# A change to a kernel

A Trainium2 kernel in raw Bass. Each change is traced through the code before it is run; then its result is given, and at the end why.

## The inputs

From the reference program:

~~~python
kernel_name = 'mk_seq_preln_d2_jaxref_r8_0a0efd'
~~~

The reference program's inputs, by name, type and shape:

~~~text
L0_attn_x: float32 [8, 256, 128]
L0_attn_qkv_w: float32 [384, 128]
L0_attn_qkv_b: float32 [384]
L0_attn_out_w: float32 [128, 128]
L0_attn_out_b: float32 [128]
L0_attn_decay_alpha: float32 [16]
L0_ffn_weight: float32 [128, 128]
L0_ffn_aux_weight1: float32 [128, 128]
L0_ffn_aux_weight2: float32 [128, 128]
L0_ffn_bias: float32 [128]
L1_attn_W_q: float32 [128, 128]
L1_attn_W_k: float32 [128, 128]
L1_attn_W_v: float32 [128, 128]
L1_attn_W_o: float32 [128, 128]
L1_attn_W_down_kv: float32 [128, 32]
L1_attn_W_up_k: float32 [32, 128]
L1_attn_W_up_v: float32 [32, 128]
L1_ffn_k0: bool [256, 512]
L1_ffn_k1: bool [512, 512]
L1_ffn_k2: bool [512, 128]
L1_ffn_s0: float32 []
L1_ffn_s1: float32 []
L1_ffn_s2: float32 []
~~~

## The kernel

This version passes the check below. Parts that the changes do not touch are left out, as marked.

~~~python
from contextlib import ExitStack
import concourse.bass as bass
from concourse import mybir
F32 = mybir.dt.float32
F16 = mybir.dt.float16
I32 = mybir.dt.int32
U32 = mybir.dt.uint32
U8 = mybir.dt.uint8
ACT = mybir.ActivationFunctionType
ALU = mybir.AluOpType
P = 128
B, T, D = 8, 256, 128
H, HD = 16, 8
ITEMS = 2 * B
QT = T // P
HALF = H // 2
FEAT = 512
EPS = 1e-5
LAMBDA = 0.01
M_QK = M_V = M_ACC = M_ATT = M_PROJ = M_OUT = 1
M_XN = M_FT = M_F0 = 0
M_MAX = (1, 0)
M_HID = (0, 0, 0, 1)
ROW_MAX = 96
ROW_POS = 97
K_SCORE, K_DIAG, K_OFF = 96, 97, 101
RING = 8
NEG_BIG = -3.0e38
ONE_ONE = 0x3C003C00
SCALE = (HD ** -0.5, D ** -0.5)
ORDER = [HALF * r + 2 * j + e for r in range(2) for e in range(2) for j in range(4)]
def layer_of(item):
    return item // B
def pairs(items):
    return items + max(0, items - B)
def build(nc, a):
    with ExitStack() as ctx:
        program(nc, ctx, a)
def program(nc, ctx, a):
    def sb(name, shape, dt=F32):
        return ctx.enter_context(nc.sbuf_tensor(name, shape, dt))
    def sem(name):
        return ctx.enter_context(nc.semaphore(name))
    def need(eng, semaphore, value):
        if value > 0:
            eng.wait_ge(semaphore, value)
# ... lines 47 to 69 left out
    ones_row = sb("ones_row", [1, P])
    eps_c = sb("eps_c", [P, QT])
    mhalf = sb("mhalf", [P, QT])
    al = sb("al", [P, H + 1])
    al_tmp = sb("al_tmp", [P, 4, H + 1])
    toe_i = sb("toe_i", [P, 3 * P], I32)
    toe = sb("toe", [P, 3 * P])
# ... lines 77 to 93 left out
    stack = sb("stack", [P, 2, 4, H, T], F16)
    vpad = sb("vpad", [P, 2, QT, H, 32])
    probs = sb("probs", [P, RING, QT, T])
# ... lines 97 to 99 left out
    parts = sb("parts", [P, 2, 4, T], F16)
    stats = sb("stats", [P, QT, 6])
    mv = sb("mv", [P, QT, 2])
    vpe = sb("vpe", [P, QT])
    rstd = sb("rstd", [P, QT])
    xn = sb("xn", [P, QT, D])
    xn_t = sb("xn_t", [P, 2, T])
    mx = sb("mx", [P, 2 * H])
    negmax = sb("negmax", [2 * HALF, 2, P], F16)
# ... lines 109 to 111 left out
    att_t = sb("att_t", [P, T])
    fstats = sb("fstats", [P, QT, 6])
    fmv = sb("fmv", [P, QT, 2])
    fvpe = sb("fvpe", [P, QT])
    frstd = sb("frstd", [P, QT])
    fxn = sb("fxn", [P, QT, D])
    fxn_t = sb("fxn_t", [P, T])
# ... lines 119 to 124 left out
    bank = [ctx.enter_context(nc.psum_tensor(f"bank{i}", [P, 512], F32)) for i in range(8)]
    ps_score, ps_main, ps_alt, ps_acc, ps_m = bank[0:2], bank[2:4], bank[4], bank[5], bank[6:8]
    def dram(name, shape):
        return nc.dram_tensor(name, shape, F16, kind="Internal").ap()
# ... lines 129 to 144 left out
    iota_ready = sem("iota_ready")
    const_ready = sem("const_ready")
    stack_zero = sem("stack_zero")
    stack_clear = sem("stack_clear")
    vpad_zero = sem("vpad_zero")
    w0_ps = sem("w0_ps")
    w0_sb = sem("w0_sb")
# ... lines 152 to 164 left out
    pos_loaded = sem("pos_loaded")
# ... lines 166 to 170 left out
    ln_stats = sem("ln_stats")
    ln_rstd = sem("ln_rstd")
    ln_xn = sem("ln_xn")
    xnt_ps = sem("xnt_ps")
    xnt_sb = sem("xnt_sb")
# ... lines 176 to 189 left out
    maxt_sb = sem("maxt_sb")
# ... lines 191 to 195 left out
    pv_done = sem("pv_done")
# ... lines 197 to 201 left out
    attt_sb = sem("attt_sb")
    proj_ps = sem("proj_ps")
    x_biased = sem("x_biased")
    x_attended = sem("x_attended")
    f_stats = sem("f_stats")
    f_rstd = sem("f_rstd")
    f_xn = sem("f_xn")
    ft_ps = sem("ft_ps")
# ... lines 210 to 213 left out
    f_lo = sem("f_lo")
    h_ps = sem("h_ps")
    h_sb = sem("h_sb")
    h_lo = sem("h_lo")
# ... lines 218 to 220 left out
    def x_item(item):
        b = item % B
        return x_sb[:, b * QT:(b + 1) * QT, :]
    proj = ((w0_t[:, 0, :], w0_t[:, 1, :], w0_t[:, 2, :], w0_t[:, 3, :]),
            (w1_raw[:, 0, :], w_eff[:, 0, :], w_eff[:, 1, :], w1_raw[:, 3, :]))
    def max_loads(groups):
        return 16 * groups + 16 * max(0, groups - 2 * B)
    def pe_weights(pe, step):
        if step == 0:
            pe.wait_ge(wkv_ready, 1)
            pe.transpose(ps_alt[:, 0:D], wkv[:, :], ident[:, :])
            pe.transpose(ps_alt[:, D:2 * D], ffn0_raw[:, 0, :], ident[:, :])
            mm = pe.matmul(ps_alt[0:1, 2 * D:3 * D], bias0_cols[:, 2:3], w0_t[:, 3, :], start=True, stop=True)
        elif step == 1:
            pe.wait_ge(wp_sb, 1)
            pe.matmul(ps_acc[0:32, 0:D], down_raw[:, :], wt2[:, 0, :], start=True, stop=True)
            pe.matmul(ps_acc[:, D:2 * D], ffn0_raw[:, 1, :], wt2[:, 1, :], start=True, stop=True)
            pe.wait_ge(brow_ready, 1)
            mm = pe.matmul(ps_acc[:, 2 * D:3 * D], ones_row[:, :], bias_row[:, :], start=True, stop=True)
        else:
            pe.wait_ge(wp_sb, 2)
            pe.matmul(ps_alt[:, 0:D], down_t[:, :], up_raw[:, 0, :], start=True, stop=True)
            pe.matmul(ps_alt[:, D:2 * D], down_t[:, :], up_raw[:, 1, :], start=True, stop=True)
            mm = pe.matmul(ps_alt[:, 2 * D:3 * D], wa_t[:, :], ffn0_raw[:, 2, :], start=True, stop=True)
        mm.then_inc(wp_ps, 1)
# ... lines 246 to 256 left out
    m_last = [None, None]
    def m_free(pe, m):
        if m_last[m] is not None:
            pe.wait_ge(*m_last[m])
    def pe_scores(pe, it, s):
        h, par = ORDER[s], it % 2
# ... lines 263 to 269 left out
    def pe_logits(pe, it, s):
        h, par = ORDER[s], it % 2
        c = 16 * it + s
        if s % HALF == 0:
            pe.wait_ge(max_loaded, max_loads(2 * it + s // HALF + 1))
            if layer_of(it):
                pe.wait_ge(ld_u[par][s // HALF], 96 * ((it - B) // 2 + 1))
        need(pe, probs_ready, c - 1)
        main = ps_main[s % 2]
        def key(v, rows, t):
            return stack[0:rows, par, v, h, t * P:(t + 1) * P]
        def query(v, rows, lo, hi):
            return stack[0:rows, par, v, h, lo:hi]
        if layer_of(it) == 0:
            if c == 0:
                pe.wait_ge(pos_loaded, 64)
                pe.wait_ge(al_id_ready, 1)
            for t in range(QT):
                o = 1 - t
                d0, f0 = t * T + t * P, t * T + o * P
                pe.matmul(main[:, d0:d0 + P], key(1, K_DIAG, t), query(0, K_DIAG, t * P, t * P + P), start=True, stop=False)
                pe.matmul(main[:, d0:d0 + P], dist16[:, :], al_id[:, 0, h, :], start=False, stop=False)
                pe.matmul(main[:, d0:d0 + P], dist16[:, :], al_id[:, 1, h, :], start=False, stop=True)
                mm = pe.matmul(main[:, f0:f0 + P], key(1, K_OFF, t), query(0, K_OFF, o * P, o * P + P), start=True, stop=True)
        else:
            pe.matmul(main[:, 0:T], key(1, K_DIAG, 0), query(0, K_DIAG, 0, T), start=True, stop=True)
            pe.matmul(main[:, T:2 * T], key(3, K_DIAG, 1), query(2, K_DIAG, 0, T), start=True, stop=True)
            need(pe, chosen, c - 16 * B)
            pe.matmul(ps_alt[:, 0:P], key(3, K_DIAG, 0), query(2, K_DIAG, 0, P), start=True, stop=True)
            mm = pe.matmul(ps_alt[:, P:2 * P], key(1, K_DIAG, 1), query(0, K_DIAG, P, T), start=True, stop=True)
        mm.then_inc(logits_ps, 1)
    def pe_pv(pe, it, g):
        need(pe, probs_ready, 16 * it + 4 * g + 4)
        if g == 0:
            need(pe, acc_ready, it)
            pe.wait_ge(v_sb, it + 1)
        r, e = g // 2, g % 2
        for t in range(QT):
            for j in range(4):
                mm = pe.matmul(ps_acc[32 * j:32 * j + 32, r * T:(r + 1) * T],
                               vpad[:, it % 2, t, HALF * r + 2 * j + e, :], probs[:, (4 * g + j) % RING, t, :],
                               start=(e == 0 and t == 0), stop=(e == 1 and t == 1))
        mm.then_inc(pv_done, 1)
    def pe_max_t(pe, it, half):
        pe.wait_ge(max_ready, 16 * it + 8 * half + 8)
        m = M_MAX[half]
        m_free(pe, m)
        pe.transpose(ps_m[m][0:16, 0:P], mx[:, 16 * half:16 * half + 16], ident[:, :]).then_inc(maxt_ps, 1)
        m_last[m] = (maxt_sb, 2 * it + half + 1)
    def pe_transpose_pair(pe, m, src):
        for t in range(QT):
            mm = pe.transpose(ps_m[m][:, t * P:(t + 1) * P], src[:, t, :], ident[:, :])
        return mm
    def pe_hidden(pe, it, g):
        m = M_HID[g]
        n1 = it - B
        if g == 0:
            pe.wait_ge(f_lo, n1 + 1)
        if g == 2:
            pe.wait_ge(h_lo, 4 * n1 + 2)
        m_free(pe, m)
        for j in range(2):
            k0 = (2 * (g % 2) + j) * P
            terms = [(w_ff0[:, k0:k0 + P], fx16[:, p, :]) for p in range(2)] if g < 2 else \
                    [(w_ff1[:, k, k0:k0 + P], fh[:, 0, p, k, :]) for k in range(4) for p in range(2)]
            for n, (w, v) in enumerate(terms):
                mm = pe.matmul(ps_m[m][:, j * T:(j + 1) * T], w, v, start=(n == 0), stop=(n == len(terms) - 1))
        mm.then_inc(h_ps, 1)
        m_last[m] = (h_sb, 4 * n1 + g + 1)
    def pe_iteration(pe, i):
        for s in range(H):
            if has(i):
                pe_scores(pe, i, s)
            if has(i - 1):
                pe_logits(pe, i - 1, s)
            if s == 0 and has(i - 1):
                pe_max_t(pe, i - 1, 1)
            if s % 4 == 1 and s > 1 and has(i - 1):
                pe_pv(pe, i - 1, s // 4 - 1)
            if s == 1 and has(i - 2):
                pe_pv(pe, i - 2, 3)
            if s == 1 and has(i + 1):
                pe.wait_ge(xnt_sb, i + 2)
                m_free(pe, M_QK)
                for w in range(2):
# ... lines 355 to 367 left out
                m_free(pe, M_FT)
                pe_transpose_pair(pe, M_FT, fxn).then_inc(ft_ps, 1)
                m_last[M_FT] = (ft_sb, i - 2)
            if s == 5 and has(i - 2):
                pe.wait_ge(acc_ready, i - 1)
                m_free(pe, M_ACC)
                for blk in range(4):
# ... lines 375 to 383 left out
                    mm = pe.matmul(out, ones_row[:, :], bf_row[:, :], start=False, stop=True)
                mm.then_inc(f0_ps, 1)
                m_last[M_F0] = (f0_tanh, i - 2)
            if s in (8, 10) and has(i - 3) and layer_of(i - 3) == 1:
                pe_hidden(pe, i - 3, (s - 8) // 2)
            if s == 7 and has(i - 2):
                pe.wait_ge(att_ready, i - 1)
                m_free(pe, M_ATT)
                pe_transpose_pair(pe, M_ATT, att).then_inc(attt_ps, 1)
                m_last[M_ATT] = (attt_sb, i - 1)
            if s == 9 and has(i):
                pe_max_t(pe, i, 0)
            if s == 11 and has(i - 2):
                pe.wait_ge(attt_sb, i - 1)
                m_free(pe, M_PROJ)
                for t in range(QT):
                    mm = pe.matmul(ps_m[M_PROJ][:, t * D:(t + 1) * D], att_t[:, t * P:(t + 1) * P],
                                   proj[layer_of(i - 2)][3], start=True, stop=True)
                mm.then_inc(proj_ps, 1)
                m_last[M_PROJ] = (x_attended, i - 1)
            if s == 12 and has(i + 2):
                pe.wait_ge(ln_xn, i + 3)
                m_free(pe, M_XN)
                pe_transpose_pair(pe, M_XN, xn).then_inc(xnt_ps, 1)
                m_last[M_XN] = (xnt_sb, i + 3)
            if s == 13 and has(i - 4) and layer_of(i - 4) == 1:
                pe.wait_ge(h_lo, 4 * (i - 3 - B))
                m_free(pe, M_OUT)
                for t in range(QT):
                    for n, (k, p) in enumerate([(k, p) for k in range(4) for p in range(2)]):
                        mm = pe.matmul(ps_m[M_OUT][:, t * D:(t + 1) * D], fh[:, 1, p, k, t * P:(t + 1) * P],
                                       w_ff2[:, k, :], start=(n == 0), stop=(n == 7))
                mm.then_inc(h2_ps, 1)
                m_last[M_OUT] = (out_ready, i - 3 - B)
            if s in (14, 15) and has(i - 3) and layer_of(i - 3) == 1:
                pe_hidden(pe, i - 3, s - 12)
            if i == 0 and s in (4, 6, 8):
                pe_weights(pe, s // 2 - 2)
    def dve_stats(dve, it, x, st, semaphore):
        for t in range(QT):
            dve.bn_stats(st[:, t, :], x[:, t, :]).then_inc(semaphore, 1)
    def dve_mean(dve, it, st, m, semaphore):
        dve.wait_ge(semaphore, 4 * it + 2)
        for t in range(QT):
            dve.bn_aggr(m[:, t, :], st[:, t, :]).then_inc(semaphore, 1)
    def dve_iteration(dve, i):
        for s in range(H):
# ... lines 431 to 454 left out
                    dve_mean(dve, f, fstats, fmv, f_stats)
            if has(i + 1):
                n = i + 1
                if s == 4:
                    if layer_of(n) == 0:
                        dve.wait_ge(qk_out, n + 1)
                    else:
                        dve.wait_ge(xf_scaled, 2 * (n - B) + 1)
                    need(dve, bounced, 48 * pairs(n))
                    dve.tensor_copy(parts[:, 0, 0:2, :], xf[:, 0:2, :]).then_inc(hi_ready, 1)
                if s == 7 and layer_of(n) == 1:
                    dve.wait_ge(xf_scaled, 2 * (n - B) + 2)
                    dve.tensor_copy(parts[:, 0, 2:4, :], xf[:, 2:4, :]).then_inc(hi_ready, 1)
            if has(i - 2):
                m = i - 2
                if s == 5:
                    dve.wait_ge(acct_ps, m + 1)
                    den = ps_m[M_ACC][:, :].rearrange("p (b j c) -> p b j c", b=4, c=16)
                    dve.reciprocal(rden[:, :, :], den[:, :, :, HD]).then_inc(rden_ready, 1)
# ... lines 474 to 478 left out
                        tt = dve.tensor_tensor(att[:, t, :].rearrange("p (r j c) -> p r j c", r=2, c=HD), num, rd,
                                               ALU.mult)
                    tt.then_inc(att_ready, 1)
                if s == 12:
                    dve.wait_ge(proj_ps, m + 1)
                    if layer_of(m) == 0:
                        dve.wait_ge(x_biased, m + 1)
                    dve.tensor_tensor(x_item(m), ps_m[M_PROJ][:, 0:T].rearrange("p (t d) -> p t d", t=QT), x_item(m),
                                      ALU.add).then_inc(x_attended, 1)
            if s == 14 and has(i - 4) and layer_of(i - 4) == 1:
                b = i - 4 - B
                dve.wait_ge(h2_ps, b + 1)
                if b >= 2:
# ... lines 492 to 494 left out
                                         op0=ALU.mult, op1=ALU.add).then_inc(out_ready, 1)
            if has(i + 2):
                n = i + 2
                if s == 7:
                    if n == 0:
                        dve.wait_ge(ld_x0, 16)
                    elif n == 1:
                        dve.wait_ge(ld_x, 16)
                    elif layer_of(n) == 1:
                        dve.wait_ge(x_ffn0, n - B + 1)
                    dve_stats(dve, n, x_item(n), stats, ln_stats)
                if s == 8:
                    need(dve, ln_xn, n)
                    dve_mean(dve, n, stats, mv, ln_stats)
            if i == 0 and s == 5:
# ... lines 510 to 512 left out
    def max_store(eng, it, half):
        eng.wait_ge(maxt_sb, 2 * it + half + 1)
        need(eng, max_loaded, max_loads(2 * it + half + 1 - 4))
        eng.dma_start(dmax[it % 2][half].rearrange("h (t q) -> (h t) q", t=QT), negmax[:, half, :]).then_inc(max_stored, 16)
    def max_load(eng, it, half):
        eng.wait_ge(max_stored, 16 * (2 * it + half + 1))
        for v in range(1 + layer_of(it)):
            eng.dma_start(stack[ROW_MAX:ROW_MAX + 1, it % 2, 2 * v, HALF * half:HALF * (half + 1), :],
                          dmax[it % 2][half:half + 1]).then_inc(max_loaded, 16)
    def act_max(act, it, half):
        act.wait_ge(maxt_ps, 2 * it + half + 1)
        need(act, max_stored, 16 * (2 * it + half - 1))
        act.activation(negmax[:, half, :], ps_m[M_MAX[half]][0:16, 0:P], ACT.Copy, scale=-1.0).then_inc(maxt_sb, 1)
    def act_hidden(act, it, g):
        n = 4 * (it - B) + g
        act.wait_ge(h_ps, n + 1)
        if g == 0:
            act.wait_ge(s2_ready, 1)
        need(act, h_lo, n - 1)
        if g in (0, 1):
            need(act, h_ps, 4 * (it - B))
        else:
            need(act, h2_ps, it - B)
        l = g // 2
        act.activation(fh[:, l, 0, 2 * (g % 2):2 * (g % 2) + 2, :],
                       ps_m[M_HID[g]][:, :].rearrange("p (k c) -> p k c", k=2), ACT.Relu,
                       scale=s2_cols[:, l:l + 1])
        act.activation(fr[:, g % 2, :], ps_m[M_HID[g]][:, :], ACT.Relu,
                       scale=s2_cols[:, l:l + 1]).then_inc(h_sb, 1)
    def act_iteration(act, i):
        for s in range(H):
            if has(i - 1):
                c = 16 * (i - 1) + s
# ... lines 546 to 553 left out
            if s == 0 and has(i - 1):
                act_max(act, i - 1, 1)
                max_store(act, i - 1, 1)
            if s == 0 and has(i - 4) and layer_of(i - 4) == 1:
                act_hidden(act, i - 4, 3)
            if s == 2 and has(i + 1):
                n = i + 1
                act.wait_ge(qk_ps, n + 1)
                if layer_of(n) == 0:
# ... lines 563 to 571 left out
                                   ACT.Copy).then_inc(qk_out, 1)
            if s == 2 and has(i - 1):
                max_load(act, i - 1, 1)
            if s == 2 and has(i - 2):
                act.wait_ge(pv_done, 4 * (i - 1))
                need(act, acct_ps, i - 2)
                act.activation(acc_sb[:, :], ps_acc[:, :], ACT.Copy).then_inc(acc_ready, 1)
# ... lines 579 to 585 left out
                for e in range(2):
                    cp = act.activation(dst[:, :, e, e, 0:HD], src[:, :, e, :], ACT.Copy)
                cp.then_inc(v_sb, 1)
            if s == 6 and has(i - 3):
                f = i - 3
                act.wait_ge(ft_ps, f + 1)
                if layer_of(f) == 0:
# ... lines 593 to 597 left out
                    need(act, h_ps, 4 * (f - B) - 2)
                    act.activation(fx16[:, 0, :], ps_m[M_FT][:, 0:T], ACT.Copy)
                act.activation(fxn_t[:, :], ps_m[M_FT][:, 0:T], ACT.Copy).then_inc(ft_sb, 1)
            if s == 8 and has(i - 2):
                act.wait_ge(attt_ps, i - 1)
                need(act, proj_ps, i - 2)
                act.activation(att_t[:, :], ps_m[M_ATT][:, 0:T], ACT.Copy).then_inc(attt_sb, 1)
# ... lines 605 to 607 left out
                act.activation(fth[:, :], ps_m[M_F0][:, 0:T], ACT.Tanh).then_inc(f0_tanh, 1)
            if s in (9, 11) and has(i - 3) and layer_of(i - 3) == 1:
                act_hidden(act, i - 3, (s - 9) // 2)
            if s == 10 and has(i):
                act_max(act, i, 0)
                max_store(act, i, 0)
            if s == 12 and has(i):
                max_load(act, i, 0)
            if s == 13 and has(i + 2):
                act.wait_ge(xnt_ps, i + 3)
                need(act, v_ps, i + 1)
                act.activation(xn_t[:, i % 2, :], ps_m[M_XN][:, 0:T], ACT.Copy).then_inc(xnt_sb, 1)
# ... lines 620 to 629 left out
                    cp = act.activation(al_id[:, p, h, :], ident[:, :], ACT.Copy, scale=alf[:, p, h:h + 1])
                if s == H - 1:
                    cp.then_inc(al_id_ready, 1)
    def pool_norm(pool, it, m, v, r, out, st_sem, r_sem, xn_sem, out_sem):
        pool.wait_ge(st_sem, 4 * (it + 1))
        need(pool, xn_sem, it)
        pool.tensor_tensor(v[:, :], m[:, :, 1], eps_c[:, :], ALU.add).then_inc(r_sem, 1)
        pool.wait_ge(r_sem, 2 * it + 1)
        pool.tensor_tensor(r[:, :], v[:, :], mhalf[:, :], ALU.pow).then_inc(r_sem, 1)
        pool.wait_ge(r_sem, 2 * it + 2)
        need(pool, out_sem, it)
        for t in range(QT):
            ts = pool.tensor_scalar(out[:, t, :], x_item(it)[:, t, :], m[:, t, 0:1], r[:, t:t + 1],
                                    ALU.subtract, ALU.mult)
        ts.then_inc(xn_sem, 1)
    def pool_low(pool, k, v):
        pool.wait_ge(hi_ready, k + 1)
        pool.tensor_tensor(parts[:, 1, v:v + 2, :], xf[:, v:v + 2, :], parts[:, 0, v:v + 2, :],
                           ALU.subtract).then_inc(lo_ready, 1)
    def pool_scale(pool, n, form):
        if form == 0:
            pool.wait_ge(qk_out, n + 1)
            if n == B:
                pool.wait_ge(tab1_ready, 1)
                pool.wait_ge(lo_ready, B)
        pool.tensor_tensor(xf[:, 2 * form:2 * form + 2, :], qk_sb[:, :, :], rowscale[:, 2 * form:2 * form + 2, :],
                           ALU.mult).then_inc(xf_scaled, 1)
    def pool_hidden(pool, it, g):
        n = 4 * (it - B) + g
        pool.wait_ge(h_sb, n + 1)
        l, k = g // 2, 2 * (g % 2)
        pool.tensor_tensor(fh[:, l, 1, k:k + 2, :], fr[:, g % 2, :].rearrange("p (k c) -> p k c", k=2),
                           fh[:, l, 0, k:k + 2, :], ALU.subtract).then_inc(h_lo, 1)
    def pool_norm_attention(pool, it):
        pool_norm(pool, it, mv, vpe, rstd, xn, ln_stats, ln_rstd, ln_xn, xnt_ps)
    def pool_bias(pool, it):
        if it == 0:
            pool.wait_ge(wp_sb, 2)
        pool.wait_ge(ln_xn, it + 1)
        pool.tensor_tensor(x_item(it), x_item(it), bias_bc[:, :].unsqueeze(1).to_broadcast([P, QT, D]),
                           ALU.add).then_inc(x_biased, 1)
    def pool_iteration(pool, i):
        f, n = i - 3, i + 1
        if has(f):
            pool_norm(pool, f, fmv, fvpe, frstd, fxn, f_stats, f_rstd, f_xn, ft_ps)
        if has(n):
            if layer_of(n) == 0:
                pool_low(pool, n, 0)
            else:
                pool_scale(pool, n, 0)
                pool_scale(pool, n, 1)
                pool_low(pool, pairs(n), 0)
        if has(i - 4) and layer_of(i - 4) == 1:
            pool_hidden(pool, i - 4, 3)
        if has(f) and layer_of(f) == 1:
            pool.wait_ge(ft_sb, f + 1)
            pool.tensor_tensor(fx16[:, 1, :], fxn_t[:, :], fx16[:, 0, :], ALU.subtract).then_inc(f_lo, 1)
        if has(n) and layer_of(n) == 1:
            pool_low(pool, pairs(n) + 1, 2)
        if has(i + 2):
            pool_norm_attention(pool, i + 2)
        if has(f) and layer_of(f) == 0:
            pool.wait_ge(f0_tanh, f + 1)
            pool.tensor_tensor(x_item(f), x_item(f), fth[:, :].rearrange("p (t d) -> p t d", t=QT),
                               ALU.add).then_inc(x_ffn0, 1)
        if has(f) and layer_of(f) == 1:
            pool_hidden(pool, f, 0)
            pool_hidden(pool, f, 1)
        if i == 0:
            pool_bias(pool, 0)
            pool_bias(pool, 1)
        if 2 <= i + 2 < B:
            pool_bias(pool, i + 2)
        if has(f) and layer_of(f) == 1:
            pool_hidden(pool, f, 2)
# ... lines 705 to 707 left out
        par = n % 2
        for half in range(2):
# ... lines 710 to 714 left out
    def sp_stack(sp, n, form, half):
        par = n % 2
        hs = slice(HALF * half, HALF * (half + 1))
        done = (ld_u if form else ld_l)[par][half]
        need(sp, logits_ps, 16 * (n - 2) + 8 * (half + 1))
        if form == 1 and n == B:
            sp.wait_ge(stack_clear, 4)
        for rep in range(2):
            sp.dma_start(stack[16 * rep:16 * rep + 16, par, 2 * form, hs, :],
                         dq[par][form, hs].rearrange("h p d t -> (p d) h t")).then_inc(done, 16)
# ... lines 725 to 747 left out
    def has(item):
        return 0 <= item < ITEMS
    LAST = ITEMS + 4
    block = ctx.enter_context(nc.Block())
    @block.sync
    def _(sp):
        sp.dma_start(x_sb[:, 0:QT, :], x_d[:, 0:QT, :]).then_inc(ld_x0, 16)
        sp.dma_start(w0_raw[:, 0:3, :], a["L0_attn_qkv_w"].rearrange("(n p) d -> p n d", p=P)).then_inc(ld_w0, 16)
        sp.dma_start(w0_raw[:, 3, :], a["L0_attn_out_w"]).then_inc(ld_w0, 16)
        sp.dma_start(bias0_rows[:, :], a["L0_attn_qkv_b"].rearrange("(n p) -> n p", p=P)).then_inc(ld_w0, 16)
        sp.wait_ge(al_zero, 1)
        sp.dma_start(al[:, 0:H], a["L0_attn_decay_alpha"].partition_broadcast(P)).then_inc(ld_alpha, 16)
        sp.dma_start(al[0:H, H:H + 1], a["L0_attn_decay_alpha"].rearrange("(h o) -> h o", o=1)).then_inc(ld_alpha, 16)
        sp.dma_start(x_sb[:, QT:, :], x_d[:, QT:, :]).then_inc(ld_x, 16)
        for n, name in enumerate(("L1_attn_W_q", "L1_attn_W_k", "L1_attn_W_v", "L1_attn_W_o")):
            sp.dma_start(w1_raw[:, n, :], a[name]).then_inc(ld_w1, 16)
        for n, name in enumerate(("L0_ffn_weight", "L0_ffn_aux_weight1", "L0_ffn_aux_weight2")):
            sp.dma_start(ffn0_raw[:, n, :], a[name]).then_inc(ld_w1, 16)
        sp.dma_start(down_raw[:, :], a["L1_attn_W_down_kv"]).then_inc(ld_w1, 16)
        sp.dma_start(up_raw[:, 0, :], a["L1_attn_W_up_k"]).then_inc(ld_w1, 16)
        sp.dma_start(up_raw[:, 1, :], a["L1_attn_W_up_v"]).then_inc(ld_w1, 16)
        sp_iteration(sp, -2)
        sp_iteration(sp, -1)
        for i in range(LAST):
            sp_iteration(sp, i)
        for p in range(2):
            sp.wait_ge(out_stored[p], 16 * B // 2)
    @block.gpsimd
    def _(pool):
        pool.memset(al[:, :], 0.0).then_inc(al_zero, 1)
        pool.memset(ident[:, :], 0.0).then_inc(id_ready, 1)
        pool.wait_ge(id_ready, 1)
        pool.affine_select(out=ident[:, :], in_=ident[:, :], compare_op=ALU.not_equal, fill=1.0, base=0,
                           pattern=[[-1, P]], channel_multiplier=1).then_inc(id_ready, 1)
        pool.iota(toe_i[:, :], [[-1, 3 * P]], base=P, channel_multiplier=1).then_inc(iota_ready, 1)
        pool.iota(cen_i[:, :], [[1, T]], base=-P, channel_multiplier=0).then_inc(iota_ready, 1)
        pool.memset(eps_c[:, :], EPS)
        pool.memset(mhalf[:, :], -0.5)
        pool.memset(ones_row[:, :], 1.0).then_inc(const_ready, 1)
        pool.wait_ge(const_ready, 1)
        pool_norm_attention(pool, 0)
        def clear(par, v, count):
            pool.memset(stack[0:ROW_MAX, par, v:v + 2, :, :].rearrange("p a h t -> p (a h t)").bitcast(U32),
                        0).then_inc(stack_zero, 1)
            pool.wait_ge(stack_zero, count)
            pool.memset(stack[ROW_MAX:P, par, v:v + 2, :, :].rearrange("p a h t -> p (a h t)").bitcast(U32),
                        ONE_ONE).then_inc(stack_clear, 1)
            pool.wait_ge(stack_clear, count)
        clear(0, 0, 1)
        pool.dma_start(bo_row[:, :], a["L0_attn_out_b"].rearrange("(o n) -> o n", o=1)).then_inc(ld_bias, 16)
        pool.dma_start(bf_row[:, :], a["L0_ffn_bias"].rearrange("(o n) -> o n", o=1)).then_inc(ld_bias, 16)
        pool.memset(vpad[:, :, :, :, :], 0.0).then_inc(vpad_zero, 1)
        pool.wait_ge(vpad_zero, 1)
        for e in range(2):
            ms = pool.memset(vpad[:, :, :, :, :].rearrange("p a t (g e) c -> p (a t g) e c", e=2)
                             [:, :, e, 16 * e + HD:16 * e + HD + 1], 1.0)
        ms.then_inc(const_ready, 1)
        pool_iteration(pool, -1)
        clear(1, 0, 2)
        pool.wait_ge(pos_ready, 1)
        pool.dma_start(dpos.rearrange("n h t -> h n t"), upos16[:, :, :]).then_inc(pos_stored, 16)
        pool.wait_ge(pos_stored, 16)
        for par in range(2):
            pool.dma_start(stack[ROW_POS:ROW_POS + 2, par, 0, :, :], dpos).then_inc(pos_loaded, 16)
            pool.dma_start(stack[ROW_POS + 2:ROW_POS + 4, par, 1, :, :], dpos).then_inc(pos_loaded, 16)
        for i in range(LAST):
            pool_iteration(pool, i)
            if 2 <= i < 4:
                clear(i - 2, 2, i + 1)
    @block.vector
    def _(dve):
        done = [0]
        def step(ins):
            done[0] += 1
            ins.then_inc(dve_setup, 1)
            dve.wait_ge(dve_setup, done[0])
# ... lines 824 to 880 left out
    def _(act):
        act.wait_ge(w0_ps, 1)
        act.activation(bias0_cols[:, :], ps_m[1][:, 0:3], ACT.Copy)
        act.activation(w0_t[:, :, :].rearrange("p n d -> p (n d)"), ps_m[0][:, :], ACT.Copy).then_inc(w0_sb, 1)
        act_iteration(act, -2)
        act.wait_ge(al_abs, 1)
        act.activation(al_tmp[:, 2, :], al_tmp[:, 1, :], ACT.Exp, scale=-1.0).then_inc(softplus, 1)
        act.wait_ge(softplus, 1)
        act.activation(al_tmp[:, 3, :], al_tmp[:, 2, :], ACT.Ln, bias=1.0).then_inc(softplus, 1)
        act_iteration(act, -1)
        for i in range(LAST):
            act_iteration(act, i)
            if i == 2:
                act.wait_ge(toe_min_ready, 1)
                act.activation(ratio[:, :], toe_min[:, :], ACT.Exp, scale=2 * LAMBDA)
                for v, sign in enumerate((-1, 1, 1, -1)):
                    ex = act.activation(rowscale[:, v, :], cen[:, :], ACT.Exp, scale=sign * LAMBDA)
                ex.then_inc(tab1_exp, 1)
                for n in range(3):
                    act.dma_start(s_cols[:, n:n + 1], a[f"L1_ffn_s{n}"].partition_broadcast(P)).then_inc(ld_s, 16)
                act.dma_start(bool_raw[:, 0:2 * FEAT].rearrange("p (n f) -> p n f", n=2),
                              a["L1_ffn_k0"].rearrange("(n p) f -> p n f", p=P)).then_inc(ld_bool, 16)
                act.dma_start(bool_raw[:, 2 * FEAT:6 * FEAT].rearrange("p (n f) -> p n f", n=4),
                              a["L1_ffn_k1"].rearrange("(n p) f -> p n f", p=P)).then_inc(ld_bool, 16)
                act.dma_start(bool_raw[:, 6 * FEAT:6 * FEAT + 4 * D].rearrange("p (n f) -> p n f", n=4),
                              a["L1_ffn_k2"].rearrange("(n p) f -> p n f", p=P)).then_inc(ld_bool, 16)
    @block.tensor
    def _(pe):
        pe.wait_ge(ld_w0, 48)
        pe.wait_ge(id_ready, 2)
        for n in range(4):
            pe.transpose(ps_m[0][:, n * D:(n + 1) * D], w0_raw[:, n, :], ident[:, :])
        pe.transpose(ps_m[1][:, 0:3], bias0_rows[:, :], ident[0:3, 0:3]).then_inc(w0_ps, 1)
        m_last[0] = m_last[1] = (w0_sb, 1)
        pe_iteration(pe, -2)
        pe_iteration(pe, -1)
        for i in range(LAST):
            pe_iteration(pe, i)
            if i == 0:
                pe.wait_ge(wp_sb, 3)
                pe.wait_ge(ld_bias, 32)
            if i == B + 2:
                pe.wait_ge(wff_ready, 7)
_INS = ['L0_attn_x', 'L0_attn_qkv_w', 'L0_attn_qkv_b', 'L0_attn_out_w', 'L0_attn_out_b', 'L0_attn_decay_alpha',
# ... lines 925 to 927 left out
def kernel(**inputs):
# ... lines 929 to 934 left out
    for name in _INS:
# ... lines 936 to 939 left out
        aps[name] = nc.dram_tensor(f"in_{name}_dram", v.shape, _mybir.dt.from_np(v.dtype), kind="ExternalInput").ap()
    aps["out"] = nc.dram_tensor("out_0_dram", (8, 256, 128), _mybir.dt.float32, kind="ExternalOutput").ap()
# ... lines 942 to 945 left out
~~~

## The check

Each version is built for the chip and then run in the instruction-level simulator with its race detector on. The run must end, and the outputs must be finite and agree with the reference within bounds. A version can fail by a data race, a semaphore race, a deadlock, NaN or inf, wrong values, a read of memory that it has not written, or a refusal by the build. The simulator fills memory that was never written with NaN and refuses most reads of bytes that still belong to an earlier tile.

## Change 1, to the kernel above

~~~diff
--- before.py
+++ after.py
@@ -17,9 +17,8 @@
 FEAT = 512
 EPS = 1e-5
 LAMBDA = 0.01
-M_QK = M_V = M_ACC = M_ATT = M_PROJ = M_OUT = 1
-M_XN = M_FT = M_F0 = 0
-M_MAX = (1, 0)
+M_QK = M_ACC = M_ATT = M_MAX = M_OUT = M_PROJ = M_XN = 1
+M_V = M_FT = M_F0 = 0
 M_HID = (0, 0, 0, 1)
 ROW_MAX = 96
 ROW_POS = 97
@@ -70,6 +69,7 @@
     ones_row = sb("ones_row", [1, P])
     eps_c = sb("eps_c", [P, QT])
     mhalf = sb("mhalf", [P, QT])
+    minus1 = sb("minus1", [P, QT])
     al = sb("al", [P, H + 1])
     al_tmp = sb("al_tmp", [P, 4, H + 1])
     toe_i = sb("toe_i", [P, 3 * P], I32)
@@ -100,7 +100,8 @@
     parts = sb("parts", [P, 2, 4, T], F16)
     stats = sb("stats", [P, QT, 6])
     mv = sb("mv", [P, QT, 2])
-    vpe = sb("vpe", [P, QT])
+    vpe = sb("vpe", [P, 2 * QT])
+    negmean = sb("negmean", [P, QT])
     rstd = sb("rstd", [P, QT])
     xn = sb("xn", [P, QT, D])
     xn_t = sb("xn_t", [P, 2, T])
@@ -112,7 +113,8 @@
     att_t = sb("att_t", [P, T])
     fstats = sb("fstats", [P, QT, 6])
     fmv = sb("fmv", [P, QT, 2])
-    fvpe = sb("fvpe", [P, QT])
+    fvpe = sb("fvpe", [P, 2 * QT])
+    fnegmean = sb("fnegmean", [P, QT])
     frstd = sb("frstd", [P, QT])
     fxn = sb("fxn", [P, QT, D])
     fxn_t = sb("fxn_t", [P, T])
@@ -145,6 +147,7 @@
     iota_ready = sem("iota_ready")
     const_ready = sem("const_ready")
     stack_zero = sem("stack_zero")
+    stack_ones = sem("stack_ones")
     stack_clear = sem("stack_clear")
     vpad_zero = sem("vpad_zero")
     w0_ps = sem("w0_ps")
@@ -298,21 +301,21 @@
             pe.matmul(ps_alt[:, 0:P], key(3, K_DIAG, 0), query(2, K_DIAG, 0, P), start=True, stop=True)
             mm = pe.matmul(ps_alt[:, P:2 * P], key(1, K_DIAG, 1), query(0, K_DIAG, P, T), start=True, stop=True)
         mm.then_inc(logits_ps, 1)
-    def pe_pv(pe, it, g):
+    def pe_pv(pe, it, g, t):
         need(pe, probs_ready, 16 * it + 4 * g + 4)
         if g == 0:
             need(pe, acc_ready, it)
             pe.wait_ge(v_sb, it + 1)
         r, e = g // 2, g % 2
-        for t in range(QT):
-            for j in range(4):
-                mm = pe.matmul(ps_acc[32 * j:32 * j + 32, r * T:(r + 1) * T],
-                               vpad[:, it % 2, t, HALF * r + 2 * j + e, :], probs[:, (4 * g + j) % RING, t, :],
-                               start=(e == 0 and t == 0), stop=(e == 1 and t == 1))
-        mm.then_inc(pv_done, 1)
+        for j in range(4):
+            mm = pe.matmul(ps_acc[32 * j:32 * j + 32, r * T:(r + 1) * T],
+                           vpad[:, it % 2, t, HALF * r + 2 * j + e, :], probs[:, (4 * g + j) % RING, t, :],
+                           start=(e == 0 and t == 0), stop=(e == 1 and t == 1))
+        if t == QT - 1:
+            mm.then_inc(pv_done, 1)
     def pe_max_t(pe, it, half):
         pe.wait_ge(max_ready, 16 * it + 8 * half + 8)
-        m = M_MAX[half]
+        m = M_MAX
         m_free(pe, m)
         pe.transpose(ps_m[m][0:16, 0:P], mx[:, 16 * half:16 * half + 16], ident[:, :]).then_inc(maxt_ps, 1)
         m_last[m] = (maxt_sb, 2 * it + half + 1)
@@ -320,22 +323,24 @@
         for t in range(QT):
             mm = pe.transpose(ps_m[m][:, t * P:(t + 1) * P], src[:, t, :], ident[:, :])
         return mm
-    def pe_hidden(pe, it, g):
+    def pe_hidden(pe, it, g, tiles):
         m = M_HID[g]
         n1 = it - B
-        if g == 0:
-            pe.wait_ge(f_lo, n1 + 1)
-        if g == 2:
-            pe.wait_ge(h_lo, 4 * n1 + 2)
-        m_free(pe, m)
-        for j in range(2):
+        if tiles[0] == 0:
+            if g == 0:
+                pe.wait_ge(f_lo, n1 + 1)
+            if g == 2:
+                pe.wait_ge(h_lo, 4 * n1 + 2)
+            m_free(pe, m)
+        for j in tiles:
             k0 = (2 * (g % 2) + j) * P
             terms = [(w_ff0[:, k0:k0 + P], fx16[:, p, :]) for p in range(2)] if g < 2 else \
                     [(w_ff1[:, k, k0:k0 + P], fh[:, 0, p, k, :]) for k in range(4) for p in range(2)]
             for n, (w, v) in enumerate(terms):
                 mm = pe.matmul(ps_m[m][:, j * T:(j + 1) * T], w, v, start=(n == 0), stop=(n == len(terms) - 1))
-        mm.then_inc(h_ps, 1)
-        m_last[m] = (h_sb, 4 * n1 + g + 1)
+        if tiles[-1] == 1:
+            mm.then_inc(h_ps, 1)
+            m_last[m] = (h_sb, 4 * n1 + g + 1)
     def pe_iteration(pe, i):
         for s in range(H):
             if has(i):
@@ -344,11 +349,11 @@
                 pe_logits(pe, i - 1, s)
             if s == 0 and has(i - 1):
                 pe_max_t(pe, i - 1, 1)
-            if s % 4 == 1 and s > 1 and has(i - 1):
-                pe_pv(pe, i - 1, s // 4 - 1)
-            if s == 1 and has(i - 2):
-                pe_pv(pe, i - 2, 3)
-            if s == 1 and has(i + 1):
+            if s % 4 in (1, 2) and s > 2 and has(i - 1):
+                pe_pv(pe, i - 1, s // 4 - 1, s % 4 - 1)
+            if s in (1, 2) and has(i - 2):
+                pe_pv(pe, i - 2, 3, s - 1)
+            if s == 2 and has(i + 1):
                 pe.wait_ge(xnt_sb, i + 2)
                 m_free(pe, M_QK)
                 for w in range(2):
@@ -368,7 +373,9 @@
                 m_free(pe, M_FT)
                 pe_transpose_pair(pe, M_FT, fxn).then_inc(ft_ps, 1)
                 m_last[M_FT] = (ft_sb, i - 2)
-            if s == 5 and has(i - 2):
+            if s in (4, 5) and has(i - 4) and layer_of(i - 4) == 1:
+                pe_hidden(pe, i - 4, 3, [s - 4])
+            if s == 7 and has(i - 2):
                 pe.wait_ge(acc_ready, i - 1)
                 m_free(pe, M_ACC)
                 for blk in range(4):
@@ -384,29 +391,16 @@
                     mm = pe.matmul(out, ones_row[:, :], bf_row[:, :], start=False, stop=True)
                 mm.then_inc(f0_ps, 1)
                 m_last[M_F0] = (f0_tanh, i - 2)
-            if s in (8, 10) and has(i - 3) and layer_of(i - 3) == 1:
-                pe_hidden(pe, i - 3, (s - 8) // 2)
-            if s == 7 and has(i - 2):
+            if s in (8, 11) and has(i - 3) and layer_of(i - 3) == 1:
+                pe_hidden(pe, i - 3, (s - 8) // 3, [0, 1])
+            if s == 9 and has(i - 2):
                 pe.wait_ge(att_ready, i - 1)
                 m_free(pe, M_ATT)
                 pe_transpose_pair(pe, M_ATT, att).then_inc(attt_ps, 1)
                 m_last[M_ATT] = (attt_sb, i - 1)
-            if s == 9 and has(i):
+            if s == 10 and has(i):
                 pe_max_t(pe, i, 0)
-            if s == 11 and has(i - 2):
-                pe.wait_ge(attt_sb, i - 1)
-                m_free(pe, M_PROJ)
-                for t in range(QT):
-                    mm = pe.matmul(ps_m[M_PROJ][:, t * D:(t + 1) * D], att_t[:, t * P:(t + 1) * P],
-                                   proj[layer_of(i - 2)][3], start=True, stop=True)
-                mm.then_inc(proj_ps, 1)
-                m_last[M_PROJ] = (x_attended, i - 1)
-            if s == 12 and has(i + 2):
-                pe.wait_ge(ln_xn, i + 3)
-                m_free(pe, M_XN)
-                pe_transpose_pair(pe, M_XN, xn).then_inc(xnt_ps, 1)
-                m_last[M_XN] = (xnt_sb, i + 3)
-            if s == 13 and has(i - 4) and layer_of(i - 4) == 1:
+            if s == 11 and has(i - 4) and layer_of(i - 4) == 1:
                 pe.wait_ge(h_lo, 4 * (i - 3 - B))
                 m_free(pe, M_OUT)
                 for t in range(QT):
@@ -415,8 +409,21 @@
                                        w_ff2[:, k, :], start=(n == 0), stop=(n == 7))
                 mm.then_inc(h2_ps, 1)
                 m_last[M_OUT] = (out_ready, i - 3 - B)
+            if s == 13 and has(i - 2):
+                pe.wait_ge(attt_sb, i - 1)
+                m_free(pe, M_PROJ)
+                for t in range(QT):
+                    mm = pe.matmul(ps_m[M_PROJ][:, t * D:(t + 1) * D], att_t[:, t * P:(t + 1) * P],
+                                   proj[layer_of(i - 2)][3], start=True, stop=True)
+                mm.then_inc(proj_ps, 1)
+                m_last[M_PROJ] = (x_attended, i - 1)
+            if s == 14 and has(i + 2):
+                pe.wait_ge(ln_xn, i + 3)
+                m_free(pe, M_XN)
+                pe_transpose_pair(pe, M_XN, xn).then_inc(xnt_ps, 1)
+                m_last[M_XN] = (xnt_sb, i + 3)
             if s in (14, 15) and has(i - 3) and layer_of(i - 3) == 1:
-                pe_hidden(pe, i - 3, s - 12)
+                pe_hidden(pe, i - 3, 2, [s - 14])
             if i == 0 and s in (4, 6, 8):
                 pe_weights(pe, s // 2 - 2)
     def dve_stats(dve, it, x, st, semaphore):
@@ -455,19 +462,19 @@
                     dve_mean(dve, f, fstats, fmv, f_stats)
             if has(i + 1):
                 n = i + 1
-                if s == 4:
+                if s == 6:
                     if layer_of(n) == 0:
                         dve.wait_ge(qk_out, n + 1)
                     else:
                         dve.wait_ge(xf_scaled, 2 * (n - B) + 1)
                     need(dve, bounced, 48 * pairs(n))
                     dve.tensor_copy(parts[:, 0, 0:2, :], xf[:, 0:2, :]).then_inc(hi_ready, 1)
-                if s == 7 and layer_of(n) == 1:
+                if s == 8 and layer_of(n) == 1:
                     dve.wait_ge(xf_scaled, 2 * (n - B) + 2)
                     dve.tensor_copy(parts[:, 0, 2:4, :], xf[:, 2:4, :]).then_inc(hi_ready, 1)
             if has(i - 2):
                 m = i - 2
-                if s == 5:
+                if s == 7:
                     dve.wait_ge(acct_ps, m + 1)
                     den = ps_m[M_ACC][:, :].rearrange("p (b j c) -> p b j c", b=4, c=16)
                     dve.reciprocal(rden[:, :, :], den[:, :, :, HD]).then_inc(rden_ready, 1)
@@ -479,13 +486,13 @@
                         tt = dve.tensor_tensor(att[:, t, :].rearrange("p (r j c) -> p r j c", r=2, c=HD), num, rd,
                                                ALU.mult)
                     tt.then_inc(att_ready, 1)
-                if s == 12:
+                if s == 13:
                     dve.wait_ge(proj_ps, m + 1)
                     if layer_of(m) == 0:
                         dve.wait_ge(x_biased, m + 1)
                     dve.tensor_tensor(x_item(m), ps_m[M_PROJ][:, 0:T].rearrange("p (t d) -> p t d", t=QT), x_item(m),
                                       ALU.add).then_inc(x_attended, 1)
-            if s == 14 and has(i - 4) and layer_of(i - 4) == 1:
+            if s == 12 and has(i - 4) and layer_of(i - 4) == 1:
                 b = i - 4 - B
                 dve.wait_ge(h2_ps, b + 1)
                 if b >= 2:
@@ -495,7 +502,7 @@
                                          op0=ALU.mult, op1=ALU.add).then_inc(out_ready, 1)
             if has(i + 2):
                 n = i + 2
-                if s == 7:
+                if s == 9:
                     if n == 0:
                         dve.wait_ge(ld_x0, 16)
                     elif n == 1:
@@ -503,7 +510,7 @@
                     elif layer_of(n) == 1:
                         dve.wait_ge(x_ffn0, n - B + 1)
                     dve_stats(dve, n, x_item(n), stats, ln_stats)
-                if s == 8:
+                if s == 10:
                     need(dve, ln_xn, n)
                     dve_mean(dve, n, stats, mv, ln_stats)
             if i == 0 and s == 5:
@@ -522,7 +529,7 @@
     def act_max(act, it, half):
         act.wait_ge(maxt_ps, 2 * it + half + 1)
         need(act, max_stored, 16 * (2 * it + half - 1))
-        act.activation(negmax[:, half, :], ps_m[M_MAX[half]][0:16, 0:P], ACT.Copy, scale=-1.0).then_inc(maxt_sb, 1)
+        act.activation(negmax[:, half, :], ps_m[M_MAX][0:16, 0:P], ACT.Copy, scale=-1.0).then_inc(maxt_sb, 1)
     def act_hidden(act, it, g):
         n = 4 * (it - B) + g
         act.wait_ge(h_ps, n + 1)
@@ -539,6 +546,13 @@
                        scale=s2_cols[:, l:l + 1])
         act.activation(fr[:, g % 2, :], ps_m[M_HID[g]][:, :], ACT.Relu,
                        scale=s2_cols[:, l:l + 1]).then_inc(h_sb, 1)
+    def act_norm(act, it, nm, r, out, r_sem, xn_sem, out_sem):
+        act.wait_ge(r_sem, 3 * (it + 1))
+        need(act, out_sem, it)
+        for t in range(QT):
+            cp = act.activation(out[:, t, :], x_item(it)[:, t, :], ACT.Identity, bias=nm[:, t:t + 1],
+                                scale=r[:, t:t + 1])
+        cp.then_inc(xn_sem, 1)
     def act_iteration(act, i):
         for s in range(H):
             if has(i - 1):
@@ -554,9 +568,9 @@
             if s == 0 and has(i - 1):
                 act_max(act, i - 1, 1)
                 max_store(act, i - 1, 1)
-            if s == 0 and has(i - 4) and layer_of(i - 4) == 1:
-                act_hidden(act, i - 4, 3)
-            if s == 2 and has(i + 1):
+            if s == 3 and has(i - 3):
+                act_norm(act, i - 3, fnegmean, frstd, fxn, f_rstd, f_xn, ft_ps)
+            if s == 3 and has(i + 1):
                 n = i + 1
                 act.wait_ge(qk_ps, n + 1)
                 if layer_of(n) == 0:
@@ -572,7 +586,7 @@
                                    ACT.Copy).then_inc(qk_out, 1)
             if s == 2 and has(i - 1):
                 max_load(act, i - 1, 1)
-            if s == 2 and has(i - 2):
+            if s == 3 and has(i - 2):
                 act.wait_ge(pv_done, 4 * (i - 1))
                 need(act, acct_ps, i - 2)
                 act.activation(acc_sb[:, :], ps_acc[:, :], ACT.Copy).then_inc(acc_ready, 1)
@@ -586,6 +600,8 @@
                 for e in range(2):
                     cp = act.activation(dst[:, :, e, e, 0:HD], src[:, :, e, :], ACT.Copy)
                 cp.then_inc(v_sb, 1)
+            if s == 5 and has(i - 4) and layer_of(i - 4) == 1:
+                act_hidden(act, i - 4, 3)
             if s == 6 and has(i - 3):
                 f = i - 3
                 act.wait_ge(ft_ps, f + 1)
@@ -598,7 +614,7 @@
                     need(act, h_ps, 4 * (f - B) - 2)
                     act.activation(fx16[:, 0, :], ps_m[M_FT][:, 0:T], ACT.Copy)
                 act.activation(fxn_t[:, :], ps_m[M_FT][:, 0:T], ACT.Copy).then_inc(ft_sb, 1)
-            if s == 8 and has(i - 2):
+            if s == 10 and has(i - 2):
                 act.wait_ge(attt_ps, i - 1)
                 need(act, proj_ps, i - 2)
                 act.activation(att_t[:, :], ps_m[M_ATT][:, 0:T], ACT.Copy).then_inc(attt_sb, 1)
@@ -608,12 +624,14 @@
                 act.activation(fth[:, :], ps_m[M_F0][:, 0:T], ACT.Tanh).then_inc(f0_tanh, 1)
             if s in (9, 11) and has(i - 3) and layer_of(i - 3) == 1:
                 act_hidden(act, i - 3, (s - 9) // 2)
-            if s == 10 and has(i):
+            if s == 12 and has(i + 2):
+                act_norm(act, i + 2, negmean, rstd, xn, ln_rstd, ln_xn, xnt_ps)
+            if s == 11 and has(i):
                 act_max(act, i, 0)
                 max_store(act, i, 0)
-            if s == 12 and has(i):
+            if s == 13 and has(i):
                 max_load(act, i, 0)
-            if s == 13 and has(i + 2):
+            if s == 14 and has(i + 2):
                 act.wait_ge(xnt_ps, i + 3)
                 need(act, v_ps, i + 1)
                 act.activation(xn_t[:, i % 2, :], ps_m[M_XN][:, 0:T], ACT.Copy).then_inc(xnt_sb, 1)
@@ -630,18 +648,15 @@
                     cp = act.activation(al_id[:, p, h, :], ident[:, :], ACT.Copy, scale=alf[:, p, h:h + 1])
                 if s == H - 1:
                     cp.then_inc(al_id_ready, 1)
-    def pool_norm(pool, it, m, v, r, out, st_sem, r_sem, xn_sem, out_sem):
+    def pool_norm(pool, it, m, v, nm, r, st_sem, r_sem, xn_sem):
         pool.wait_ge(st_sem, 4 * (it + 1))
         need(pool, xn_sem, it)
-        pool.tensor_tensor(v[:, :], m[:, :, 1], eps_c[:, :], ALU.add).then_inc(r_sem, 1)
-        pool.wait_ge(r_sem, 2 * it + 1)
-        pool.tensor_tensor(r[:, :], v[:, :], mhalf[:, :], ALU.pow).then_inc(r_sem, 1)
-        pool.wait_ge(r_sem, 2 * it + 2)
-        need(pool, out_sem, it)
-        for t in range(QT):
-            ts = pool.tensor_scalar(out[:, t, :], x_item(it)[:, t, :], m[:, t, 0:1], r[:, t:t + 1],
-                                    ALU.subtract, ALU.mult)
-        ts.then_inc(xn_sem, 1)
+        pool.tensor_tensor(v[:, QT:2 * QT], m[:, :, 0], minus1[:, :], ALU.mult)
+        pool.tensor_tensor(v[:, 0:QT], m[:, :, 1], eps_c[:, :], ALU.add).then_inc(r_sem, 1)
+        pool.wait_ge(r_sem, 3 * it + 1)
+        pool.tensor_tensor(r[:, :], v[:, 0:QT], mhalf[:, :], ALU.pow).then_inc(r_sem, 1)
+        pool.wait_ge(r_sem, 3 * it + 2)
+        pool.tensor_tensor(nm[:, :], v[:, QT:2 * QT], r[:, :], ALU.mult).then_inc(r_sem, 1)
     def pool_low(pool, k, v):
         pool.wait_ge(hi_ready, k + 1)
         pool.tensor_tensor(parts[:, 1, v:v + 2, :], xf[:, v:v + 2, :], parts[:, 0, v:v + 2, :],
@@ -661,7 +676,7 @@
         pool.tensor_tensor(fh[:, l, 1, k:k + 2, :], fr[:, g % 2, :].rearrange("p (k c) -> p k c", k=2),
                            fh[:, l, 0, k:k + 2, :], ALU.subtract).then_inc(h_lo, 1)
     def pool_norm_attention(pool, it):
-        pool_norm(pool, it, mv, vpe, rstd, xn, ln_stats, ln_rstd, ln_xn, xnt_ps)
+        pool_norm(pool, it, mv, vpe, negmean, rstd, ln_stats, ln_rstd, ln_xn)
     def pool_bias(pool, it):
         if it == 0:
             pool.wait_ge(wp_sb, 2)
@@ -671,19 +686,20 @@
     def pool_iteration(pool, i):
         f, n = i - 3, i + 1
         if has(f):
-            pool_norm(pool, f, fmv, fvpe, frstd, fxn, f_stats, f_rstd, f_xn, ft_ps)
+            pool_norm(pool, f, fmv, fvpe, fnegmean, frstd, f_stats, f_rstd, f_xn)
         if has(n):
             if layer_of(n) == 0:
                 pool_low(pool, n, 0)
             else:
                 pool_scale(pool, n, 0)
                 pool_scale(pool, n, 1)
-                pool_low(pool, pairs(n), 0)
-        if has(i - 4) and layer_of(i - 4) == 1:
-            pool_hidden(pool, i - 4, 3)
         if has(f) and layer_of(f) == 1:
             pool.wait_ge(ft_sb, f + 1)
             pool.tensor_tensor(fx16[:, 1, :], fxn_t[:, :], fx16[:, 0, :], ALU.subtract).then_inc(f_lo, 1)
+        if has(n) and layer_of(n) == 1:
+            pool_low(pool, pairs(n), 0)
+        if has(i - 4) and layer_of(i - 4) == 1:
+            pool_hidden(pool, i - 4, 3)
         if has(n) and layer_of(n) == 1:
             pool_low(pool, pairs(n) + 1, 2)
         if has(i + 2):
@@ -718,7 +734,7 @@
         done = (ld_u if form else ld_l)[par][half]
         need(sp, logits_ps, 16 * (n - 2) + 8 * (half + 1))
         if form == 1 and n == B:
-            sp.wait_ge(stack_clear, 4)
+            sp.wait_ge(stack_clear, 6)
         for rep in range(2):
             sp.dma_start(stack[16 * rep:16 * rep + 16, par, 2 * form, hs, :],
                          dq[par][form, hs].rearrange("h p d t -> (p d) h t")).then_inc(done, 16)
@@ -783,17 +799,21 @@
         pool.iota(cen_i[:, :], [[1, T]], base=-P, channel_multiplier=0).then_inc(iota_ready, 1)
         pool.memset(eps_c[:, :], EPS)
         pool.memset(mhalf[:, :], -0.5)
+        pool.memset(minus1[:, :], -1.0)
         pool.memset(ones_row[:, :], 1.0).then_inc(const_ready, 1)
         pool.wait_ge(const_ready, 1)
         pool_norm_attention(pool, 0)
-        def clear(par, v, count):
-            pool.memset(stack[0:ROW_MAX, par, v:v + 2, :, :].rearrange("p a h t -> p (a h t)").bitcast(U32),
-                        0).then_inc(stack_zero, 1)
-            pool.wait_ge(stack_zero, count)
-            pool.memset(stack[ROW_MAX:P, par, v:v + 2, :, :].rearrange("p a h t -> p (a h t)").bitcast(U32),
-                        ONE_ONE).then_inc(stack_clear, 1)
-            pool.wait_ge(stack_clear, count)
-        clear(0, 0, 1)
+        def clear(par, v, value):
+            return pool.memset(stack[:, par, v, :, :].rearrange("p h t -> p (h t)").bitcast(U32), value)
+        def clear_l(par):
+            clear(par, 0, 0).then_inc(stack_zero, 1)
+            pool.wait_ge(stack_zero, par + 1)
+            pool.memset(stack[ROW_MAX:P, par, 0, :, :].rearrange("p h t -> p (h t)").bitcast(U32),
+                        ONE_ONE).then_inc(stack_ones, 1)
+            pool.wait_ge(stack_ones, par + 1)
+            clear(par, 1, ONE_ONE).then_inc(stack_clear, 1)
+        clear_l(0)
+        pool_iteration(pool, -1)
         pool.dma_start(bo_row[:, :], a["L0_attn_out_b"].rearrange("(o n) -> o n", o=1)).then_inc(ld_bias, 16)
         pool.dma_start(bf_row[:, :], a["L0_ffn_bias"].rearrange("(o n) -> o n", o=1)).then_inc(ld_bias, 16)
         pool.memset(vpad[:, :, :, :, :], 0.0).then_inc(vpad_zero, 1)
@@ -802,8 +822,7 @@
             ms = pool.memset(vpad[:, :, :, :, :].rearrange("p a t (g e) c -> p (a t g) e c", e=2)
                              [:, :, e, 16 * e + HD:16 * e + HD + 1], 1.0)
         ms.then_inc(const_ready, 1)
-        pool_iteration(pool, -1)
-        clear(1, 0, 2)
+        clear_l(1)
         pool.wait_ge(pos_ready, 1)
         pool.dma_start(dpos.rearrange("n h t -> h n t"), upos16[:, :, :]).then_inc(pos_stored, 16)
         pool.wait_ge(pos_stored, 16)
@@ -812,8 +831,8 @@
             pool.dma_start(stack[ROW_POS + 2:ROW_POS + 4, par, 1, :, :], dpos).then_inc(pos_loaded, 16)
         for i in range(LAST):
             pool_iteration(pool, i)
-            if 2 <= i < 4:
-                clear(i - 2, 2, i + 1)
+            if 2 <= i < 6:
+                clear(i // 2 - 1, 2 + i % 2, ONE_ONE if i % 2 else 0).then_inc(stack_clear, 1)
     @block.vector
     def _(dve):
         done = [0]
~~~

### Trace

1. The hunks in order.
 - Constants: `M_V` moves from bank `ps_m[1]` to `ps_m[0]`. `M_XN` and both halves of `M_MAX` now use `ps_m[1]`.
 - Buffers: `minus1`, `negmean` and `fnegmean` are new; `vpe` and `fvpe` double. Growth is a few dozen bytes per partition.
 - Semaphore: `stack_ones` is new.
 - PE: `pe_pv` is split by `t`, `pe_hidden` by `tiles`. QK moves to s=2, hidden 3 to s=4,5 of the next iteration, ACC to 7, ATT to 9, max to 10, OUT to 11, PROJ to 13, XN to 14.
 - DVE: slots move to match.
 - ACT: `act_norm` is new; other slots shift.
 - Pool: `pool_norm` yields `rstd` and `negmean` instead of `xn`; low and hidden work is reordered.
 - SP: the wait on `stack_clear` rises from 4 to 6.
 - Pool setup: `clear` becomes per plane, `clear_l` is added, `pool_iteration(pool, -1)` comes earlier, and layer-1 clears run at i=2..5.

2. Norm, trip 0. Pool writes `v[:, QT:2*QT]`, then `v[:, 0:QT]` with an increment to 1, and waits for 1. `pow` makes 2, a wait follows, and `nm` makes 3. ACT waits `3 * (it + 1)` = 3. For trip 8 the values are 25, 26, 27 and the wait is 27. Can trip 1 overwrite `rstd` while ACT reads it? `need(pool, xn_sem, it)` waits for ACT's increment. `mv` is guarded by `need(dve, ln_xn, n)`, and `xn` by `need(act, out_sem, it)`. `minus1` is memset before the `const_ready` increment that Pool awaits. An ACTIVATE computes func(scale·in + bias) with per-partition pointers, as the Trainium skill's ScalarE page states, so x·r − mean·r is legal and correct.

3. `pool_bias` changes `x_item` after ACT reads it. It waits `ln_xn >= it + 1`, now incremented by ACT. Does this close a cycle? `pool_bias(0)` and `pool_bias(1)` need ACT iterations −2 and −1. The latter needs `pool_norm_attention(1)`, inside `pool_iteration(-1)`, already passed. `pool_bias(2)` needs the norm for item 2, issued before it in the same Pool iteration. No cycle.

4. Bank 1 on PE in a middle iteration: max half 1 (s0), QK (s2), hidden 3 (s4,5), ACC (s7), ATT (s9), max half 0 (s10), OUT (s11), PROJ (s13), XN (s14).
 - Hidden 3 is freed by ACT's QK read at s3. ACC is freed by `act_hidden(i-4, 3)` at ACT s5. Max waits for `attt_sb` at ACT s10.
 - OUT waits for `maxt_sb` at ACT s11, where `act_hidden` g=1 comes first and needs PE's hidden g=1. On PE the line `if s in (8, 11)` precedes OUT, so that matmul is already issued.
 - PROJ waits for `out_ready`, DVE s12, which needs only `h2_ps` from PE s11. XN waits for DVE's s13 add. The chain runs forward.

5. Bank 0: g=0 at s8, g=1 at s11 after ACT s9, g=2 at s14,15 after ACT s11. The split group sets `m_last` only at the second tile, with no bank-0 user printed between. V and FT slots are partly left out of `pe_iteration`; not guessed.

6. `pe_pv`: g=0 at s5,6; g=1 at s9,10; g=2 at s13,14; g=3 at the next s1,2. `t = s % 4 - 1` gives 0 and 1, and `s - 1` gives the same for g=3. `pv_done` rises once per g. ACT waits for `4 * (i - 1)` at s3, after PE s2. `start` remains at e=0,t=0 and the next r starts after the former r finished in that bank, so clearing bits there loses nothing.

7. Pool order in layer 1: `ft_sb` (ACT s6), `pool_low` (DVE s6), hidden 3 (ACT s5), then low 2 (DVE s8), then norm (DVE s10). PE s8 needs `f_lo`, whose predecessors all lie at s≤6. No cycle.

8. Contents of `stack`. Plane 0 becomes 0 with rows 96+ at one; plane 1 becomes all ones. Rows 32..95 of a key plane now hold 1 rather than 0, but query rows there are 0 as far as the printed load of rows 0..31 shows. Layer-1 plane 2 is all zero; row 96 comes from `max_load`, and `K_DIAG` = 97 stops there. Finite and equal in value. i=2..5 clears (0,2), (0,3), (1,2), (1,3); with two from `clear_l` the count is 6, as SP waits.

9. Removed waits. Old `clear` ended with `pool.wait_ge(stack_clear, count)`. New `clear_l` ends with `clear(par, 1, ONE_ONE).then_inc(stack_clear, 1)` and no wait. Who next writes plane 1?
 - par 0: Pool later awaits `vpad_zero`, incremented by a younger Pool memset; each core is FIFO, so the older one is done. For SP's loads the younger `pool_low` increment serves likewise.
 - par 1: `clear_l(1)` is followed by `wait_ge(pos_ready, 1)`, the `dpos` store, `wait_ge(pos_stored, 16)`, and then `pool.dma_start(stack[ROW_POS + 2:ROW_POS + 4, par, 1, :, :], dpos)`.

10. For par 1 that DMA writes rows 99 and 100 of plane 1, inside the 128-row memset. Does any wait order them? `stack_ones >= 2` precedes the memset. `pos_stored` counts a DMA that reads `upos16` only. The setter of `pos_ready` is left out, but the positions come from `alpha` and index tables, and nothing printed ties them to the last memset.

11. Could Pool queue order serve? The skill's GPSIMD page says completion does not hold back the next Pool instruction and the cores are not synchronised; descriptors come from a pair of cores, while rows 99 and 100 belong to core 6. So issue order does not stand for completion. In time the `dpos` round trip of about 2 µs may hide it, but that is no ordering. If the memset landed late it would also put ones over positions.

12. Forecast. The lone unclosed access is the `pos_loaded` DMA into `stack[99:101, 1, 1]` against the plane-1 memset, two unordered writes on every schedule. A race report is the likeliest first failure. The doubt is whether the detector credits Pool's program order to its DMAs; if so, the version passes.

Verdict before the run: it fails with a data race (chance of passing: 40 in 100).

### Result

The version failed with a data race.

~~~text
RaceCondition: Single-core race (core 0)
WRITE(stack) without proper synchronization with prior op WRITE(stack) which is Pool instruction #34, but this WRITE is only synchronized with Pool instructions through #33. The current op is SDMA packets on SWDGE queue 0 (qPoolDynamic) engines 0,1 (#6 on engine 0).
Prior Instruction I-631 :  PL Memset wait:S[stack_ones]>=2 out=[dt.uint32@stack_set+10240:[[16384, 128], [1, 2048]]] mode=Const constant=1006648320  update:S[stack_clear]++1
Current Instruction I-638 :  PL DMACopy out=[dt.float16@stack_set+3264512:[[32768, 2], [1, 4096]]] in=[dt.float16@dpos_set:[[4096, 2], [1, 4096]]] queue=qPoolDynamic mode=Copy oob_is_err=True cce_op=AluOpType.bypass single_packet=False ant_dge_precooked=False  update:S[pos_loaded]+=16
~~~

## Trying a fix

Step 10 found it. I-631 is Pool #34, the plane-1 memset of `clear_l(1)`, guarded by `stack_ones` >= 2; I-638 is the `pos_loaded` DMA into that plane, covered only through #33. The repair must supply that memset's completion, `stack_clear` >= 2, before the DMA is issued.

~~~diff
--- before.py
+++ after.py
@@ -827,4 +827,5 @@
         pool.dma_start(dpos.rearrange("n h t -> h n t"), upos16[:, :, :]).then_inc(pos_stored, 16)
         pool.wait_ge(pos_stored, 16)
+        pool.wait_ge(stack_clear, 2)
         for par in range(2):
             pool.dma_start(stack[ROW_POS:ROW_POS + 2, par, 0, :, :], dpos).then_inc(pos_loaded, 16)
~~~

Each `clear_l` raises `stack_clear` once, so 2 is reached only when both plane-1 memsets have finished, and both lie earlier on Pool, so the wait cannot deadlock. The four later increments are issued after this wait, and SP's total of 6 stands. The overlap with `pos_ready` and the `dpos` store is kept. What remains is a fault the first report hid, most likely in moved slots whose partners are left out. Chance of passing: 87 in 100.

The patched version passed the check.

The run confirms that the race is gone and that no second fault shows in the simulator; the patched version was not run on a chip. The patch cures the fault: the plane-1 memsets must complete before the `pos_loaded` DMAs are issued. It keeps every part of the change, and gives up only an overlap of those memsets with these DMAs, half of which touch plane 0. No run tested the moved slots singly.

## Why change 1 failed

Pool issue order is not completion: a DMA that Pool issues may write bytes of an earlier Pool memset only after a wait that covers that memset or an explicit drain. The rule comes from the message and from the Trainium skill's GPSIMD page. Before the change, `clear` ended with `pool.wait_ge(stack_clear, count)`, so `clear(1, 0, 2)` had finished first.

On a chip (not run) a late memset would put ones over positions. The `dpos` round trip of about 2 µs may hide this but guarantees nothing.

The trace in hindsight. The forecast was right, and by the real cause. Steps 9 and 10 decided it.

Step 4 is unsupported in "needs only `h2_ps`": the DVE code also opens `if b >= 2:`, whose body is left out and may hold a further wait.

Step 10 left the setter of `pos_ready` open, and inferred from the source of the positions that it does not cover the memset. The message settles it, and also step 12's doubt: Pool's program order is not credited to its DMA.

Steps 4 and 5 lean on left-out bank users in `pe_iteration`. The patched version's pass shows no failure there.

To carry over. When the wait that ended a Pool clearing helper is dropped, check that some wait or an explicit drain still covers each memset, a wait through the memset's own increment or through a later one that implies its completion, before any DMA touches the same bytes, a DMA that Pool itself issues included.
